# A change to a kernel

A Trainium2 kernel in raw Bass. Each change is traced through the code before it is run; then its result is given, and at the end why.

## The inputs

From the reference program:

~~~python
kernel_name = 'mk_gnn_ffn_d1_gnn_r8_753b46'
~~~

The reference program's inputs, by name, type and shape:

~~~text
x: float32 [6250, 256]
src: int32 [200000]
dst: int32 [200000]
L0_gnn_W_l: float32 [256, 256]
L0_gnn_b_l: float32 [256]
L0_gnn_W_r: float32 [256, 256]
L0_gnn_ln_gamma: float32 [256]
L0_gnn_ln_beta: float32 [256]
L0_ffn_gate_w: float32 [256, 8]
L0_ffn_gate_b: float32 [8]
L0_ffn_w1: float32 [8, 256, 1024]
L0_ffn_b1: float32 [8, 1024]
L0_ffn_w2: float32 [8, 1024, 256]
L0_ffn_b2: float32 [8, 256]
~~~

## The kernel

This version passes the check below. Parts that the changes do not touch are left out, as marked.

~~~python
import math
from contextlib import ExitStack
import concourse.bass as bass
from concourse import mybir
F32 = mybir.dt.float32
I32 = mybir.dt.int32
F16 = mybir.dt.float16
ALU = mybir.AluOpType
ACT = mybir.ActivationFunctionType
AX = mybir.AxisListType
P = 128
N, D = 6250, 256
E = 200000
X, F = 8, 1024
CAP = -(-5 * N // (4 * X))
EPS = 1e-5
NT = -(-N // P)
# ... lines 18 to 20 left out
ROW = D + 4
PROB, TOKEN, RSTD, NMR = D, D + 1, D + 2, D + 3
NOBODY = 1 << 20
G = 8
# ... lines 25 to 31 left out
RSQRT_GUESS = 0x5F3759DF
SCALE = 4096.0
COUNT_SCALE = 16.0
# ... lines 35 to 46 stand in the diff
    m = expected(lo, hi)
    return math.ceil((m + 4 * math.sqrt(m)) / P)
GROUP_CHUNKS = [[chunks_for(t * P + q * GD, t * P + (q + 1) * GD) for q in range(TG)] for t in range(T)]
TILE_CHUNKS = [sum(c) for c in GROUP_CHUNKS]
TILE_COL = [sum(TILE_CHUNKS[:t]) for t in range(T + 1)]
COUNT_COLS = TILE_COL[T]
GATHER_CHUNKS = [chunks_for(t * P, (t + 1) * P) for t in range(T, NT)]
GATHER_COL = [sum(GATHER_CHUNKS[:u]) for u in range(NT - T + 1)]
GATHER_COLS = GATHER_COL[NT - T]
CAPS = [c for tile in GROUP_CHUNKS for c in tile] + GATHER_CHUNKS
# ... lines 57 to 66 stand in the diff
SLOTS = 6
ONEHOTS = 3
BLOCKS = -(-GATHER_COLS // COLS)
COUNT_BANKS = 4
TILE_OF = [u for u, c in enumerate(GATHER_CHUNKS) for _ in range(c)]
ROW_EDGES = 200
EDGE_ROWS = E // ROW_EDGES
EP = 125
EN = E // EP
# ... lines 76 to 86 stand in the diff
        dense = range(0)
        if t:
            turn, turns = mine.index(k) - 1, len(mine) - 1
            dense = range(NT * turn // turns, NT * (turn + 1) // turns) if turn >= 0 else range(0)
        at += n * chunk + len(dense) * source
# ... lines 92 to 101 left out
    while j < BLOCKS:
        out.append((None, T - 1, range(0), [j]))
        j += 1
    return out
STEPS = steps()
DENSE_DONE = {t: s for s, (_, t, dense, _) in enumerate(STEPS) if NT - 1 in dense}
# ... lines 108 to 114 stand in the diff
TAKE_DENSE, TAKE_TILE = {}, {}
for t_, s_ in DENSE_DONE.items():
    TAKE_DENSE.setdefault(min(max(s_ + 2, KEEP_STEP), len(STEPS) - 1), []).append(t_)
for u_, s_ in enumerate(TILE_DONE):
    later = TILE_FIRST[u_ + 2] if u_ + 2 < NT - T else len(STEPS) - 1
    take = min(max(s_ + 2, KEEP_STEP), later)
    assert take >= KEEP_STEP
# ... lines 122 to 129 stand in the diff
OPEN_BATCHES = [sum(batch_end(i) is None for i in range(k + 1)) for k in range(len(BATCHES))]
OPEN_BLOCKS = [sum(block_end(i) is None for i in range(j + 1)) for j in range(BLOCKS)]
class Own:
    def __init__(self, eng, sem):
        self.eng, self.sem, self.n, self.off, self.per = eng, sem, 0, None, None
    def __call__(self, ins):
        ins.then_inc(self.sem, 1)
        self.n += 1
        return ins
    def wait(self):
        self.eng.wait_ge(self.sem, self.n if self.off is None else self.off + self.n)
# ... lines 141 to 148 left out
def groups(eng, body, own=None, per=0):
# ... lines 150 to 157 left out
def staggered(eng, ahead, body, own=None, per=0):
# ... lines 159 to 172 left out
class Range:
# ... lines 174 to 176 left out
    def load(self, row):
        self.eng.load(self.regs, row)
        lo, hi = self.regs
        return (self.eng.snap(lo, min_val=0, max_val=NT - 1),
                self.eng.snap(hi, min_val=1, max_val=NT))
def gnn_moe(nc, x, src, dst, w_l, b_l, w_r, gamma, beta, gate_w, gate_b, w1, b1, w2, b2, out):
    ctx = ExitStack()
    with ctx:
        def sb(name, shape, dt=F32):
            return ctx.enter_context(nc.sbuf_tensor(name, shape, dt))
        def ps(name, shape):
            return ctx.enter_context(nc.psum_tensor(name, shape, F32))
        def sem(name):
            return ctx.enter_context(nc.semaphore(name))
        xn_table = nc.dram_tensor("xn_table", (N, 2 * D), F16).ap()
        slot_table = nc.dram_tensor("slot_table", (X * CAP, ROW), F32).ap()
# ... lines 193 to 198 stand in the diff
        rows_flat = sb("rows", [P, NT * ROW])
        rows = rows_flat[:, :].rearrange("p (t d) -> p t d", t=NT)
        counts = rows_flat[:, 0:NT * P].bitcast(F16).rearrange("p (b h d) -> p b h d", b=2, h=NT)
        hot = rows_flat[:, NT * P:NT * P + HOT_BATCHES * BATCH * HOT // 2].bitcast(F16).rearrange(
            "p (s w) -> p s w", w=HOT)
        assert NT * P + HOT_BATCHES * BATCH * HOT // 2 <= NT * ROW
# ... lines 205 to 207 left out
        sums_flat = sb("sums", [P, (NT + 1) * CNT])
        sums = sums_flat[:, CNT:].rearrange("p (t d) -> p t d", t=NT)
# ... lines 210 to 213 left out
        assert (2 * G + 2 * HALF) * D <= SLOTS * COLS * GROW // 2
        stage_flat = sb("stage", [P, 2 * G * ROW])
        stage = stage_flat[:, :].rearrange("p (b g d) -> p b g d", b=2, g=G)
        o = 0
        codes = stage_flat[:, o:o + COUNT_COLS].bitcast(I32)
# ... lines 219 to 242 stand in the diff
        ranges = sb("ranges", [EP, EN // ROW_EDGES, 2], I32)
        again = sb("again", [1, 1], I32)
        lanes_now = sb("lanes_now", [P, len(LARGE)])
        over_sb = sb("over", [P, 4])
# ... lines 247 to 272 left out
        var = sb("var", [P, G])
        rs2 = sb("rs", [P, 2, G])
        nt_ = sb("nt_", [P, G])
        nmr2 = sb("nmr", [P, 2, G])
        rs, nmr = rs2[:, 0, :], nmr2[:, 0, :]
# ... lines 278 to 286 stand in the diff
        o = 4 * EN
        firsts_wide = sums_flat[:, o:o + EDGE_ROWS]
# ... lines 289 to 305 stand in the diff
                "p (t e) -> p t e", e=X)
        picked, score, descend, before, place = (route(k) for k in range(5))
        notfirst = route(5).rearrange("p t e -> p (t e)").rearrange("p (e t) -> p e t", e=X)
        slot_ix = sb("slot_ix", [P, NT], I32)
        token_ix = sb("token_ix", [P, NT], I32)
# ... lines 311 to 333 left out
        pC = [pH[0], pH[1], pT[0], pT[1]]
        pD, pB, pA = pR[0], pR[1], [pS, pG]
        x_in = [sem(f"x_in{g}") for g in range(len(GROUPS))]
# ... lines 337 to 344 stand in the diff
        norm_found, xn_ready, high_ready, pieces_ready, xs_ready, xn_stored, transposed0, xT_sb0, r_ps0, r_sb0 = (
            sem(s) for s in ("norm_found", "xn_ready", "high_ready", "pieces_ready", "xs_ready", "xn_stored", "transposed0",
                             "xT_sb0", "r_ps0", "r_sb0"))
# ... lines 348 to 354 stand in the diff
        gathered = [sem(f"gathered{s}") for s in range(SLOTS)]
        onehot_ready, block_summed, gather_summed, gather_taken, sums_cleared = (sem(s) for s in (
            "onehot_ready", "block_summed", "gather_summed", "gather_taken", "sums_cleared"))
        over_found, over_ps, again_ready = sem("over_found"), sem("over_ps"), sem("again_ready")
        fb_in, fb_gathered, fb_hot_ready, fb_summed, fb_taken, fb_done, general_over = (sem(s) for s in (
            "fb_in", "fb_gathered", "fb_hot_ready", "fb_summed", "fb_taken", "fb_done", "general_over"))
        w_l_in, back, group_back = sem("w_l_in"), sem("back"), sem("group_back")
        sums_ready, mean_ready, xT_ps2, xT_sb2, f_ps, g_sb, x1_ready, x1_stored, x2_ready, gT_ps, gT_sb, gate_ps, gate_sb = (
            sem(s) for s in ("sums_ready", "mean_ready", "xT_ps2", "xT_sb2", "f_ps", "g_sb", "x1_ready", "x1_stored",
                             "x2_ready", "gT_ps", "gT_sb", "gate_ps", "gate_sb"))
        shifted, exped, picked_ready, counts_ps, slots_ready, dispatched = (sem(s) for s in (
            "shifted", "exped", "picked_ready", "counts_ps", "slots_ready", "dispatched"))
        weights_in = [sem(f"weights_in{b}") for b in range(2)]
        rows_in = [sem(f"rows_in{b}") for b in range(2)]
        in_normed, inT_ps, inT_sb, hid_ps, hid_sb, y_ps, y_taken, y_ready = (sem(s) for s in (
            "in_normed", "inT_ps", "inT_sb", "hid_ps", "hid_sb", "y_ps", "y_taken", "y_ready"))
        b1_set = sem("b1_set")
        scattered = [sem(f"scattered{b}") for b in range(2)]
        scatter_claimed, final_free = sem("scatter_claimed"), sem("final_free")
# ... lines 374 to 379 left out
        def block_free(eng, j):
            u = block_end(j)
            if u is None:
                eng.wait_ge(block_summed, OPEN_BLOCKS[j])
# ... lines 384 to 390 stand in the diff
            edges = dst.rearrange("(p n) -> p n", p=EP)
            sp.dma_start(dst_i.bitcast(I32), edges).then_inc(dst_in, 16)
            sp.dma_start(src_i.bitcast(I32), src.rearrange("(p n) -> p n", p=EP)).then_inc(src_in, 16)
            def load_x(g):
# ... lines 395 to 400 stand in the diff
            sp.wait_ge(firsts_made, 1)
# ... lines 402 to 407 stand in the diff
            sp.wait_ge(codes_made, 1)
            sp.dma_start(code_table.rearrange("(p n) -> p n", p=EP), code_i.bitcast(I32)).then_inc(code_stored, 16)
            for g in range(4, 6):
                load_x(g)
            sp.wait_ge(tail_cleared, 1)
# ... lines 413 to 430 stand in the diff
                c, at = GATHER_CHUNKS[u], GATHER_COL[u]
                first = sp.snap(start[0], min_val=0, max_val=E - P * c)
                for ix, of in ((src_ix, src), (dst_ix, dst)):
                    sp.dma_start(ix[:, at:at + c], of[bass.ds(first, P * c)].rearrange("(p c) -> p c", p=P)
                                 ).then_inc(gather_ix_in[k], 16)
            def store_xn(g):
                t0, nt = GROUPS[g]
                sp.wait_ge(pieces_ready, t0 + nt)
                if nt == G:
                    sp.dma_start(xn_table[t0 * P:(t0 + G) * P, :].rearrange("(t p) d -> p t d", p=P),
                                 pieces[:, t0:t0 + G, 0:2 * D]).then_inc(xn_stored, 16)
# ... lines 442 to 444 left out
            for g, (t0, nt) in enumerate(GROUPS):
# ... lines 446 to 449 left out
                for b, h0 in enumerate(range(0, nt, HALF)):
                    n = min(HALF, nt - h0)
                    sp.wait_ge(res_biased, t0 + h0 + n)
# ... lines 453 to 468 stand in the diff
                         fill[:, :].unsqueeze(1).to_broadcast([P, full, ROW])).then_inc(table_filled, 16)
            sp.dma_start(slot_table[full * P:X * CAP, :], fill[0:X * CAP - full * P, :]).then_inc(table_filled, 16)
            sp.wait_ge(ranges_stored, 16)
            sp.wait_ge(again_ready, 1)
            rows_again = sp.value_load(again[0:1, 0:1], min_val=1, max_val=EDGE_ROWS)
# ... lines 474 to 479 left out
            sp.wait_ge(tile_summed, T)
            def load_back(t0, nt, b, g):
                at = bass.ds(t0, nt) if nt > 1 else slice(t0, t0 + 1)
                sp.dma_start(resid[:, at, :], res_table[:, at, :]).then_inc(back, 16)
                sp.dma_start(rows[:, at, 0:D], rows_table[:, at, :]).then_inc(back, 16)
# ... lines 485 to 487 left out
            def store_x1(t0, nt, b, g):
                sp.wait_ge(x1_ready, g + 1)
                if nt == G:
                    sp.dma_start(out[bass.ds(t0 * P, G * P), :].rearrange("(t p) d -> p t d", p=P),
                                 rows[:, bass.ds(t0, G), 0:D]).then_inc(x1_stored, 16)
# ... lines 493 to 500 left out
            def load_rows(e, b):
                first = e * CAP
# ... lines 503 to 506 left out
                sp.dma_start(slot_rows[b][0:TOK_LAST, TOK_TILES - 1, :],
                             slot_table[bass.ds(first + full, TOK_LAST), :]).then_inc(rows_in[b], 16)
# ... lines 509 to 522 left out
        @block.gpsimd
        def _(pool):
# ... lines 525 to 537 stand in the diff
            nc.gpsimd.affine_select(out=ident[:, :], in_=ident[:, :], compare_op=ALU.not_equal, fill=1.0, base=0,
# ... lines 539 to 551 stand in the diff
                           allow_small_or_imprecise_dtypes=True).then_inc(pool_consts, 1)
            nc.gpsimd.iota(key16[:, :].rearrange("p (h d) -> p h d", d=GD), [[1, NT], [NT, GD]], base=0,
                           channel_multiplier=0, allow_small_or_imprecise_dtypes=True).then_inc(pool_consts, 1)
            nc.gpsimd.iota(tile_base[:, :], [[P, NT]], base=0, channel_multiplier=0,
                           allow_small_or_imprecise_dtypes=True).then_inc(pool_consts, 1)
            nc.gpsimd.iota(token_ix[:, :], [[P, NT]], base=0, channel_multiplier=1).then_inc(pool_consts, 1)
            for k, pattern in enumerate(PATTERNS):
                at, q = PATTERN_COL[k], 0
                while q < TG:
                    c = pattern[q]
                    n = next((m for m in range(q, TG) if pattern[m] != c), TG) - q
                    own(nc.gpsimd.iota(bases[:, at:at + n * c].rearrange("p (n c) -> p n c", c=c), [[NT, n], [0, c]],
                                       base=NT * q, channel_multiplier=0, allow_small_or_imprecise_dtypes=True))
                    at, q = at + n * c, q + n
# ... lines 566 to 569 left out
            nc.gpsimd.memset(fill[:, TOKEN:TOKEN + 1].bitcast(I32), NOBODY).then_inc(fill_ready, 1)
# ... lines 571 to 633 left out
        def _(pe):
            def transpose_rows(at, of, n, ready, at_rows=P):
                for k in range(DK):
                    last = nc.tensor.transpose(at[:, k * P:k * P + n], of[0:n, k * P:(k + 1) * P], ident[0:n, 0:n])
                return last.then_inc(ready, 1)
            pe.wait_ge(pool_consts, POOL_CONSTS)
# ... lines 640 to 642 left out
            for g, (t0, nt) in enumerate(GROUPS):
                for j in range(nt + 1):
# ... lines 645 to 648 left out
                    if j > 0:
# ... lines 650 to 652 left out
                        for k in range(DK):
                            done = nc.tensor.matmul(pR[c][:, 0:D], xT[:, c, k * P:(k + 1) * P], w_r_sb[:, k, :],
                                                    start=(k == 0), stop=(k == DK - 1))
                        done.then_inc(r_ps0, 1)
            def count_batch(s):
                t, c0, n = BATCHES[s]
# ... lines 659 to 672 stand in the diff
            def sum_sources(t, sources):
# ... lines 674 to 680 stand in the diff
                    nc.tensor.matmul(pD[:, 0:CNT], of, pieces[:, h, D:D + CNT], start=first, stop=False)
                    done = nc.tensor.matmul(pD[:, 0:D], of, pieces[:, h, 0:D], start=False, stop=last)
                    if last:
                        done.then_inc(tile_summed, 1)
            def sum_block(j):
                pe.wait_ge(gathered[j % SLOTS], 16 * (GATHER_COLS - j * COLS if j == BLOCKS - 1 else COLS)
                           + 16 * COLS * (j // SLOTS))
                pe.wait_ge(onehot_ready, j + 1)
                for k in range(j * COLS, min((j + 1) * COLS, GATHER_COLS)):
                    u = TILE_OF[k]
                    first, last = k == GATHER_COL[u], k == GATHER_COL[u + 1] - 1
                    of, rows_in_slot = onehot[:, j % ONEHOTS, k % COLS, :], gath[:, (j % SLOTS) * COLS + k % COLS, :]
# ... lines 693 to 695 left out
                    done = nc.tensor.matmul(pA[u % 2][:, 0:D], of, rows_in_slot[:, 0:D], start=False, stop=last)
                    if last:
                        done.then_inc(gather_summed, 1)
                    elif k % COLS == COLS - 1:
                        done.then_inc(block_summed, 1)
            def general():
# ... lines 702 to 706 left out
                with pe.Fori(0, rows_again) as j:
# ... lines 708 to 710 left out
                    with pe.Fori(*tiles.load(fb_range)):
                        pe.reg_add(item, item, 1)
                        pe.wait_ge(fb_hot_ready, pe.snap(item))
                        for c in range(FB_COLS):
                            nc.tensor.matmul(pB[:, 0:CNT], fb_hot[:, c, :], fb_gath[:, c, D:D + CNT],
                                             start=(c == 0), stop=False)
                            last = nc.tensor.matmul(pB[:, 0:D], fb_hot[:, c, :], fb_gath[:, c, 0:D],
# ... lines 718 to 752 left out
            def gate2(t0, nt, b, g):
                for j in range(nt + 1):
# ... lines 755 to 758 left out
                    if j > 0:
# ... lines 760 to 762 left out
                        for k in range(DK):
                            last = nc.tensor.matmul(pG[:, (j - 1) * X:j * X], x2T[:, (j - 1) % 2, k * P:(k + 1) * P],
# ... lines 765 to 777 left out
            def two_experts(i, last):
                for b in range(2):
# ... lines 780 to 782 left out
                    for h, (c0, cn) in enumerate(HALVES):
                        for f in range(FK):
                            u = h * FK + f
                            pe.wait_ge(hid_sb, i * (4 * FK) + b * 2 * FK + u + 1)
                            for k in range(DK):
                                done = nc.tensor.matmul(pH[u % 2][:, 0:cn], w1_sb[b][:, k, f * P:(f + 1) * P],
                                                        inT[:, k, c0:c0 + cn], start=(k == 0), stop=(k == DK - 1))
                            done.then_inc(hid_ps, 1)
                    for m in range(TOK_TILES):
# ... lines 792 to 799 left out
                        for f in range(FK):
                            done = nc.tensor.matmul(pR[m % 2][0:n, 0:D], hidden[:, f, m * P:m * P + n],
# ... lines 802 to 809 left out
        def _(act):
# ... lines 811 to 846 left out
                        nc.scalar.copy(res_stage[:, (j - 1) // HALF, (j - 1) % HALF, :],
                                       pR[(j - 1) % 2][:, 0:D]).then_inc(r_sb0, 1)
# ... lines 849 to 859 stand in the diff
                    else:
# ... lines 861 to 867 stand in the diff
            nc.scalar.copy(sums_flat[:, :], fill[:, 0:1].to_broadcast([P, (NT + 1) * CNT])).then_inc(sums_cleared, 1)
            for t in range(T):
# ... lines 870 to 935 left out
        def _(dve):
# ... lines 937 to 993 left out
            nc.vector.tensor_scalar(ranges[:, :, 1], ranges[:, :, 1], 1.0, None, ALU.add).then_inc(ranges_found, 1)
            def stats(g):
# ... lines 996 to 999 left out
                nc.vector.engine_nop().then_inc(norm_found, 1)
            def add_xn(g):
# ... lines 1002 to 1004 left out
                nc.vector.tensor_tensor(v, v, xn_stage[:, g % 2, 0:nt, :], ALU.add).then_inc(xs_ready, 1)
                dve.wait_ge(high_ready, g + 1)
# ... lines 1007 to 1019 stand in the diff
            nc.vector.tensor_copy(row_ix[:, :], row_found[:, 1, :]).then_inc(rows_found, 1)
            stats(1)
            dve.wait_ge(row_edges_in, 16 * ROUNDS)
            below_rows = below[:, 0:ROUNDS * ROW_EDGES].rearrange("p (r n) -> p r n", r=ROUNDS)
            own(nc.vector.tensor_tensor(below_rows, row_edges[:, :, :],
                                        thresholds[:, :].unsqueeze(2).to_broadcast([P, ROUNDS, ROW_EDGES]), ALU.is_lt))
# ... lines 1026 to 1049 stand in the diff
                t, c0, _ = BATCHES[k]
                n, b = min(PART, TILE_CHUNKS[t] - c0), PARTS.index(k) % 2
# ... lines 1052 to 1059 stand in the diff
                own(nc.vector.tensor_copy(lane_dup[:, b, 0:n, :], lane_i.bitcast(I32).unsqueeze(2).to_broadcast([P, n, 4])))
                own(nc.vector.tensor_scalar(key_f, key_i.bitcast(I32), KEY_UNIT, -float(t * TG * NT), ALU.mult, ALU.add))
                own.wait()
                own(nc.vector.tensor_tensor(key_dup[:, b, 0:n, :], key_f.unsqueeze(2).to_broadcast([P, n, 4]),
                                            bases[:, base:base + n].unsqueeze(2).to_broadcast([P, n, 4]), ALU.subtract))
                own.wait()
            PARTS = [k for k, (_, c0, _) in enumerate(BATCHES) if c0 % PART == 0]
            def one_hots(k):
                t, c0, n = BATCHES[k]
# ... lines 1069 to 1071 left out
                at = (k % HOT_BATCHES) * BATCH
                if k >= HOT_BATCHES:
                    batch_free(dve, k - HOT_BATCHES)
                for v, like, of, w in ((hot[:, at:at + n, 0:P], lane16, lane_dup, P), (hot[:, at:at + n, P:HOT], key16, key_dup, GW)):
                    done = nc.vector.tensor_tensor(
# ... lines 1077 to 1079 left out
                done.then_inc(hots_ready, 1)
            def gather_hots(j):
# ... lines 1082 to 1084 left out
                while k0 < k1:
                    u = TILE_OF[k0]
                    c, n = k0 - GATHER_COL[u], min(k1, GATHER_COL[u + 1]) - k0
                    if c == 0:
                        dve.wait_ge(gather_ix_in[0 if u < 3 else 1], 16 * 2 * (3 if u < 3 else NT - T - 3))
# ... lines 1090 to 1095 left out
                    done = nc.vector.tensor_tensor(
                        onehot[:, j % ONEHOTS, k0 % COLS:k0 % COLS + n, :].rearrange("p n (a b) -> p n a b", b=4),
                        lane16[:, :].rearrange("p (a b) -> p a b", b=4).unsqueeze(1).to_broadcast([P, n, P // 4, 4]),
                        rel_dup[:, u % 2, c:c + n, :].unsqueeze(2).to_broadcast([P, n, P // 4, 4]), ALU.is_equal)
                    k0 += n
                done.then_inc(onehot_ready, 1)
# ... lines 1102 to 1108 stand in the diff
                nc.vector.tensor_reduce(over_sb[:, 0:1], over_sb[:, 1:4], AX.X, ALU.max).then_inc(over_found, 1)
            def find_keep():
                dve.wait_ge(over_ps, 1)
# ... lines 1112 to 1118 left out
                nc.vector.engine_nop().then_inc(again_ready, 1)
                dve.wait_ge(sums_cleared, 1)
            def take_dense(t):
                dve.wait_ge(tile_summed, t + 1)
                nc.vector.scalar_tensor_tensor(sums[:, t, :], pD[:, 0:CNT], flags[:, 2:3], sums[:, t, :],
                                               ALU.mult, ALU.add).then_inc(dense_taken, 1)
            def take_tile(u):
                dve.wait_ge(gather_summed, u + 1)
                nc.vector.scalar_tensor_tensor(sums[:, T + u, :], pA[u % 2][:, 0:CNT], flags[:, 1:2], sums[:, T + u, :],
                                               ALU.mult, ALU.add).then_inc(gather_taken, 1)
# ... lines 1129 to 1317 left out
~~~

## The check

Each version is built for the chip and then run in the instruction-level simulator with its race detector on. The run must end, and the outputs must be finite and agree with the reference within bounds. A version can fail by a data race, a semaphore race, a deadlock, NaN or inf, wrong values, a read of memory that it has not written, or a refusal by the build. The simulator fills memory that was never written with NaN and refuses most reads of bytes that still belong to an earlier tile.

## Change 1, to the kernel above

~~~diff
--- before.py
+++ after.py
@@ -35,12 +35,14 @@
 MOST = 2048.0
 CNT = D + 1
 GROW = 2 * D + 2
-T = 24
-GD = 8
+T = 28
+GD = 4
 TG = P // GD
 GW = GD * NT
 NG = T * TG
-KEY_UNIT = 1.0 / GD
+PAIR = 2
+PG = TG // PAIR
+KEY_UNIT = 1.0 / 8
 def expected(lo, hi):
     return E * (math.sqrt(min(hi, N) / N) - math.sqrt(min(lo, N) / N))
 def chunks_for(lo, hi):
@@ -57,10 +59,11 @@
 NCAP = len(CAPS)
 PATTERNS = sorted(set(map(tuple, GROUP_CHUNKS)), reverse=True)
 PATTERN_COL = [sum(sum(p) for p in PATTERNS[:k]) for k in range(len(PATTERNS) + 1)]
-LARGE = [q for q in range(TG) if GROUP_CHUNKS[0][q] * P > MOST]
+PAIR_CHUNKS = [[sum(c[q * PAIR:(q + 1) * PAIR]) for q in range(PG)] for c in GROUP_CHUNKS]
+LARGE = [q for q in range(PG) if max(GROUP_CHUNKS[0][q * PAIR:(q + 1) * PAIR]) * P > MOST]
 assert LARGE == list(range(len(LARGE))) and max(c for tile in GROUP_CHUNKS[1:] for c in tile) * P <= MOST
 BATCH = 8
-HOT_BATCHES = 3
+HOT_BATCHES = 4
 HOT = P + GW
 PART = 8 * BATCH
 COLS = 4
@@ -76,11 +79,11 @@
 ROUNDS = -(-(NCAP + 1) // P)
 FB_COLS = 2
 FB_P = ROW_EDGES // FB_COLS
-assert EDGE_ROWS * ROW_EDGES == E == EP * EN and EN % ROW_EDGES == 0 and NG % (32 * ROUNDS) == 0
+assert EDGE_ROWS * ROW_EDGES == E == EP * EN and EN % ROW_EDGES == 0 and NCAP <= (P - 1) * ROUNDS
 BATCHES = [(t, c0, min(BATCH, TILE_CHUNKS[t] - c0)) for t in range(T) for c0 in range(0, TILE_CHUNKS[t], BATCH)]
 CHUNK_GROUP = [[q for q in range(TG) for _ in range(GROUP_CHUNKS[t][q])] for t in range(T)]
 def steps():
-    chunk, source, gathered, pace, lag = 0.20, 0.23, 0.24, 5.1, 2
+    chunk, source, gathered, pace, lag = 0.12, 0.23, 0.24, 6.0, 2
     out, at, j = [], 0.0, 0
     for k, (t, c0, n) in enumerate(BATCHES):
         mine = [i for i, b in enumerate(BATCHES) if b[0] == t]
@@ -108,7 +111,7 @@
 BLOCK_STEP = {j: s for s, (_, _, _, blocks) in enumerate(STEPS) for j in blocks}
 TILE_FIRST = [BLOCK_STEP[GATHER_COL[u] // COLS] for u in range(NT - T)]
 TILE_DONE = [BLOCK_STEP[(GATHER_COL[u + 1] - 1) // COLS] for u in range(NT - T)]
-LARGE_STEP = max(k for k, (t, c0, _) in enumerate(BATCHES) if t == 0 and c0 < sum(GROUP_CHUNKS[0][q] for q in LARGE))
+LARGE_STEP = max(k for k, (t, c0, _) in enumerate(BATCHES) if t == 0 and c0 < sum(PAIR_CHUNKS[0][q] for q in LARGE))
 OVER_STEP, OVER_PE_STEP, KEEP_STEP = LARGE_STEP + 3, LARGE_STEP + 4, LARGE_STEP + 6
 GENERAL_STEP = next(k for k, b in enumerate(BATCHES) if b[0] == 6)
 GENERAL_BLOCK = sum(len(s[3]) for s in STEPS[:GENERAL_STEP]) + 2
@@ -122,8 +125,8 @@
     TAKE_TILE.setdefault(take, []).append(u_)
 def batch_end(k):
     t, c0, n = BATCHES[k]
-    q = CHUNK_GROUP[t][c0 + n - 1]
-    return t * TG + q if c0 + n == TILE_CHUNKS[t] or CHUNK_GROUP[t][c0 + n] != q else None
+    q = CHUNK_GROUP[t][c0 + n - 1] // PAIR
+    return t * PG + q if c0 + n == TILE_CHUNKS[t] or CHUNK_GROUP[t][c0 + n] // PAIR != q else None
 def block_end(j):
     k = min((j + 1) * COLS, GATHER_COLS) - 1
     return TILE_OF[k] if k + 1 == GATHER_COLS or TILE_OF[k + 1] != TILE_OF[k] else None
@@ -193,6 +196,8 @@
         code_table = nc.dram_tensor("code_table", (E,), I32).ap()
         first_table = nc.dram_tensor("first_table", (EDGE_ROWS,), F32).ap()
         start_table = nc.dram_tensor("start_table", (ROUNDS * P,), I32).ap()
+        load_table = nc.dram_tensor("load_table", (ROUNDS * P,), I32).ap()
+        room_table = nc.dram_tensor("room_table", (ROUNDS * P,), F32).ap()
         range_table = nc.dram_tensor("range_table", (EDGE_ROWS, 2), I32).ap()
         rows_table = nc.dram_tensor("rows_table", (P, NT, D), F32).ap()
         res_table = nc.dram_tensor("res_table", (P, NT, D), F32).ap()
@@ -219,24 +224,27 @@
         o += COUNT_COLS
         src_ix = stage_flat[:, o:o + GATHER_COLS].bitcast(I32)
         o += GATHER_COLS
-        dst_ix = stage_flat[:, o:o + GATHER_COLS].bitcast(I32)
-        o += GATHER_COLS
-        decoded = [stage_flat[:, o + k * PART:o + (k + 1) * PART] for k in range(3)]
-        o += 3 * PART
         bases = stage_flat[:, o:o + PATTERN_COL[-1] // 2 + 1].bitcast(F16)
         o += PATTERN_COL[-1] // 2 + 1
+        start_row = stage_flat[0:1, o:o + NCAP].bitcast(I32)
+        o += NCAP
+        assert o <= 2 * G * ROW, o
+        o = NT * P + HOT_BATCHES * BATCH * HOT // 2
+        decoded = [rows_flat[:, o + k * PART:o + (k + 1) * PART] for k in range(3)]
+        o += 3 * PART
         lane_dup, key_dup, rel_dup = (
-            stage_flat[:, a:a + 4 * n].bitcast(F16).rearrange("p (b n k) -> p b n k", b=2, k=4)
+            rows_flat[:, a:a + 4 * n].bitcast(F16).rearrange("p (b n k) -> p b n k", b=2, k=4)
             for a, n in ((o, PART), (o + 4 * PART, PART), (o + 8 * PART, max(GATHER_CHUNKS))))
-        o += 8 * PART + 4 * max(GATHER_CHUNKS)
-        assert o <= 2 * G * ROW, o
+        assert o + 8 * PART + 4 * max(GATHER_CHUNKS) <= NT * ROW
         onehot = sb("onehot", [P, ONEHOTS, COLS, P], F16)
         lane16 = sb("lane16", [P, P], F16)
         key16 = sb("key16", [P, GW], F16)
         thresholds = sb("thresholds", [P, ROUNDS])
-        row_found = sb("row_found", [P, 5, ROUNDS])
+        row_found = sb("row_found", [P, 6, ROUNDS])
         row_ix = sb("row_ix", [P, ROUNDS], I32)
-        starts = sb("starts", [P, ROUNDS], I32)
+        starts = sb("starts", [P, 2, ROUNDS], I32)
+        next_start = sb("next_start", [P, ROUNDS], I32)
+        room = sb("room", [P, ROUNDS])
         next_first = sb("next_first", [EP, 2], I32)
         firsts = sb("firsts", [EP, EN // ROW_EDGES])
         ranges_f = sb("ranges_f", [EP, EN // ROW_EDGES, 2])
@@ -278,9 +286,8 @@
         rdeg = sb("rdeg", [P, NT])
         routing = sb("routing", [P, NT * X + 6 * NT])
         logits = routing[:, 0:NT * X].rearrange("p (t e) -> p t e", e=X)
+        dst_ix = routing[:, 0:GATHER_COLS].bitcast(I32)
         small = routing[:, NT * X:].rearrange("p (k t) -> p k t", k=6)
-        start_row = routing[0:1, 0:ROUNDS * P].bitcast(I32)
-        assert ROUNDS * P <= NT * X + 6 * NT
         fill = sb("fill", [P, ROW])
         o = 0
         dst_i, src_i, code_i, bad = (sums_flat[0:EP, k * EN:(k + 1) * EN] for k in range(4))
@@ -289,17 +296,15 @@
         row_edges = sums_flat[:, o + EDGE_ROWS:o + EDGE_ROWS + ROUNDS * ROW_EDGES].bitcast(I32).rearrange(
             "p (r n) -> p r n", r=ROUNDS)
         o += EDGE_ROWS + ROUNDS * ROW_EDGES
-        below = sums_flat[:, o:o + EDGE_ROWS]
-        o += EDGE_ROWS
+        below = sums_flat[:, o:o + max(EDGE_ROWS, ROUNDS * ROW_EDGES)]
+        o += max(EDGE_ROWS, ROUNDS * ROW_EDGES)
         w_r_sb = sums_flat[:, o:o + DK * D].rearrange("p (k d) -> p k d", k=DK)
         o += DK * D
         b_l_sb = sums_flat[:, o:o + D]
         beta_sb = sums_flat[:, o + D:o + 2 * D]
         o += 2 * D
-        room_row = sums_flat[0:1, o:o + NCAP]
-        o += NCAP
         assert o <= (NT + 1) * CNT, o
-        latest_row, found_row, gap_row = (bad[0:1, k * 512:k * 512 + NCAP + 1] for k in range(3))
+        room_row = bad[0:1, 0:ROUNDS * P]
         n8 = NT * X
         def route(k):
             return stage_flat[:, k * n8:(k + 1) * n8].rearrange(
@@ -337,8 +342,8 @@
         dst_in, src_in, next_in, codes_made, code_stored, firsts_made, firsts_stored, firsts_in, rows_found, row_edges_in = (
             sem(s) for s in ("dst_in", "src_in", "next_in", "codes_made", "code_stored", "firsts_made", "firsts_stored",
                              "firsts_in", "rows_found", "row_edges_in"))
-        last_set, starts_found, starts_stored, starts_in, starts_ready, ranges_found, ranges_stored = (sem(s) for s in (
-            "last_set", "starts_found", "starts_stored", "starts_in", "starts_ready", "ranges_found", "ranges_stored"))
+        room_set, room_stored, room_in, last_set, starts_found, starts_stored, loads_stored, next_start_in, starts_ready, ranges_found, ranges_stored = (sem(s) for s in (
+            "room_set", "room_stored", "room_in", "last_set", "starts_found", "starts_stored", "loads_stored", "next_start_in", "starts_ready", "ranges_found", "ranges_stored"))
         consts_in, b1_in, table_filled, fill_ready, tail_cleared, pool_consts, pool_step, dve_step = (sem(s) for s in (
             "consts_in", "b1_in", "table_filled", "fill_ready", "tail_cleared", "pool_consts", "pool_step", "dve_step"))
         pe_passed, dve_passed, act_passed = sem("pe_passed"), sem("dve_passed"), sem("act_passed")
@@ -348,7 +353,7 @@
         r_biased, res_biased, rows_spilled, b1T_ps, b1T_sb, keys_set, ones_set = (sem(s) for s in (
             "r_biased", "res_biased", "rows_spilled", "b1T_ps", "b1T_sb", "keys_set", "ones_set"))
         res_spilled = [sem(f"res_spilled{b}") for b in range(2)]
-        codes_in = [sem(f"codes_in{k}") for k in range(3)]
+        codes_in = [sem(f"codes_in{t}") for t in range(T)]
         gather_ix_in = [sem(f"gather_ix_in{k}") for k in range(2)]
         hots_ready, hots_used, counts_ps1, counts_taken, tile_summed, dense_taken = (sem(s) for s in (
             "hots_ready", "hots_used", "counts_ps1", "counts_taken", "tile_summed", "dense_taken"))
@@ -384,7 +389,7 @@
             else:
                 eng.wait_ge(gather_summed, u + 1)
         CONSTS = 5 * 16
-        POOL_CONSTS = 9
+        POOL_CONSTS = 8
         block = ctx.enter_context(nc.Block())
         @block.sync
         def _(sp):
@@ -395,6 +400,8 @@
                 sp.dma_start(rows[:, g * G:(g + 1) * G, 0:D],
                              x[g * G * P:(g + 1) * G * P, :].rearrange("(t p) d -> p t d", p=P)).then_inc(x_in[g], 16)
             load_x(0)
+            sp.wait_ge(room_set, 1)
+            sp.dma_start(room_table.rearrange("(a n) -> a n", a=1), room_row).then_inc(room_stored, 16)
             sp.wait_ge(last_set, 1)
             sp.dma_start(next_first[0:EP - 1, :], edges[1:EP, 0:2]).then_inc(next_in, 16)
             load_x(1)
@@ -402,6 +409,8 @@
             sp.dma_start(first_table.rearrange("(p n) -> p n", p=EP), firsts[:, :]).then_inc(firsts_stored, 16)
             for g in range(2, 4):
                 load_x(g)
+            sp.wait_ge(room_stored, 16)
+            sp.dma_start(room[:, :], room_table.rearrange("(p r) -> p r", p=P)).then_inc(room_in, 16)
             sp.wait_ge(firsts_stored, 16)
             sp.dma_start(firsts_wide, first_table.rearrange("(a n) -> a n", a=1).to_broadcast([P, EDGE_ROWS])
                          ).then_inc(firsts_in, 16)
@@ -413,18 +422,23 @@
             sp.dma_start(rows[0:LAST, NT - 1, 0:D], x[(NT - 1) * P:N, :]).then_inc(x_in[6], 16)
             sp.wait_ge(ranges_found, 1)
             sp.dma_start(range_table.rearrange("(p n) w -> p n w", p=EP), ranges[:, :, :]).then_inc(ranges_stored, 16)
-            sp.wait_ge(starts_found, 1)
-            sp.dma_start(start_table.rearrange("(p r) -> p r", p=P), starts[:, :]).then_inc(starts_stored, 16)
+            sp.wait_ge(starts_found, 2)
+            sp.dma_start(start_table.rearrange("(p r) -> p r", p=P), starts[:, 0, :]).then_inc(starts_stored, 16)
+            sp.dma_start(load_table.rearrange("(p r) -> p r", p=P), starts[:, 1, :]).then_inc(loads_stored, 16)
+            sp.wait_ge(loads_stored, 16)
+            sp.dma_start(start_row, load_table[0:NCAP].rearrange("(a c) -> a c", a=1)).then_inc(starts_ready, 16)
             sp.wait_ge(starts_stored, 16)
-            sp.dma_start(start_row, start_table.rearrange("(a c) -> a c", a=1)).then_inc(starts_in, 16)
-            start = [sp.alloc_register(f"sp_start{q}") for q in range(TG)]
-            def count_codes(t, k):
-                sp.load(start, start_row[0:1, t * TG:(t + 1) * TG])
+            sp.dma_start(next_start[0:P - 1, :], start_table[1:1 + (P - 1) * ROUNDS].rearrange("(p r) -> p r", p=P - 1)
+                         ).then_inc(next_start_in, 16)
+            start = [sp.alloc_register(f"sp_start{q}") for q in range(16)]
+            def count_codes(t):
                 at = TILE_COL[t]
                 for q, c in enumerate(GROUP_CHUNKS[t]):
-                    first = sp.snap(start[q], min_val=0, max_val=E - P * c)
+                    if q % 16 == 0:
+                        sp.load(start, start_row[0:1, t * TG + q:t * TG + q + 16])
+                    first = sp.snap(start[q % 16], min_val=0, max_val=E - P * c)
                     sp.dma_start(codes[:, at:at + c], code_table[bass.ds(first, P * c)].rearrange("(p c) -> p c", p=P)
-                                 ).then_inc(codes_in[k], 16)
+                                 ).then_inc(codes_in[t], 16)
                     at += c
             def gather_ixs(u, k):
                 sp.load(start[0:1], start_row[0:1, NG + u:NG + u + 1])
@@ -453,16 +467,16 @@
                     sp.dma_start(res_table[:, t0 + h0:t0 + h0 + n, :], res_stage[:, b, 0:n, :]).then_inc(res_spilled[b], 16)
                 if g == 2:
                     sp.wait_ge(code_stored, 16)
-                    sp.wait_ge(starts_ready, 1)
-                    count_codes(0, 0)
+                    sp.wait_ge(starts_ready, 16)
+                    count_codes(0)
                     for u in range(3):
                         gather_ixs(u, 0)
             for t in range(1, 4):
-                count_codes(t, 1)
+                count_codes(t)
             for u in range(3, NT - T):
                 gather_ixs(u, 1)
             for t in range(4, T):
-                count_codes(t, 2)
+                count_codes(t)
             sp.wait_ge(fill_ready, 1)
             full = X * CAP // P
             sp.dma_start(slot_table[0:full * P, :].rearrange("(p t) d -> p t d", p=P),
@@ -525,13 +539,18 @@
             own = Own(pool, pool_step)
             nc.gpsimd.memset(rows[:, NT - 1, :], 0.0).then_inc(tail_cleared, 1)
             pool.wait_ge(tail_cleared, 1)
-            some = NG // ROUNDS
-            own(nc.gpsimd.iota(thresholds[:, :], [[GD, ROUNDS]], base=0, channel_multiplier=GD * ROUNDS,
-                               allow_small_or_imprecise_dtypes=True))
-            own.wait()
-            own(nc.gpsimd.iota(thresholds[some:P, :], [[P, ROUNDS]], base=T * P, channel_multiplier=P * ROUNDS,
-                               allow_small_or_imprecise_dtypes=True))
-            own.wait()
+            nc.gpsimd.iota(thresholds[:, :], [[GD, ROUNDS]], base=0, channel_multiplier=GD * ROUNDS,
+                           allow_small_or_imprecise_dtypes=True).then_inc(pool_consts, 1)
+            nc.gpsimd.iota(row_found[:, 0, :], [[P, ROUNDS]], base=T * P - NG * P, channel_multiplier=P * ROUNDS,
+                           allow_small_or_imprecise_dtypes=True).then_inc(pool_consts, 1)
+            k = 0
+            while k < ROUNDS * P:
+                c = CAPS[k] if k < NCAP else 0
+                n = next((m for m in range(k, NCAP) if CAPS[m] != c), NCAP if k < NCAP else ROUNDS * P) - k
+                own(nc.gpsimd.memset(room_row[:, k:k + n], float(P * c)))
+                k += n
+            own.wait()
+            nc.gpsimd.engine_nop().then_inc(room_set, 1)
             own(nc.gpsimd.memset(ones[:, :], 1.0))
             own(nc.gpsimd.memset(ident[:, :], 0.0))
             own.wait()
@@ -539,13 +558,6 @@
                                     pattern=[[-1, P]], channel_multiplier=1).then_inc(pool_consts, 1)
             nc.gpsimd.affine_select(out=upper[:, :], in_=ones[:, :], compare_op=ALU.is_ge, fill=0.0, base=0,
                                     pattern=[[1, P]], channel_multiplier=-1).then_inc(pool_consts, 1)
-            k = 0
-            while k < NCAP:
-                n = next((m for m in range(k, NCAP) if CAPS[m] != CAPS[k]), NCAP) - k
-                own(nc.gpsimd.memset(room_row[:, k:k + n], float(P * CAPS[k])))
-                k += n
-            own.wait()
-            nc.gpsimd.engine_nop().then_inc(pool_consts, 2)
             nc.gpsimd.iota(lane[:, :], [[1, P]], base=0, channel_multiplier=0,
                            allow_small_or_imprecise_dtypes=True).then_inc(pool_consts, 1)
             nc.gpsimd.iota(lane16[:, :], [[1, P]], base=0, channel_multiplier=0,
@@ -659,14 +671,15 @@
                 pe.wait_ge(hots_ready, s + 1)
                 for c in range(n):
                     q = CHUNK_GROUP[t][c0 + c]
-                    g = t * TG + q
-                    first, last = CHUNK_GROUP[t].index(q) == c0 + c, c0 + c + 1 == CHUNK_GROUP[t].index(q) + GROUP_CHUNKS[t][q]
+                    g, half = t * PG + q // PAIR, q % PAIR
+                    start = CHUNK_GROUP[t].index(q)
+                    first, last = start == c0 + c, c0 + c + 1 == start + GROUP_CHUNKS[t][q]
                     slot = (s % HOT_BATCHES) * BATCH + c
-                    if first and g >= COUNT_BANKS:
+                    if first and half == 0 and g >= COUNT_BANKS:
                         pe.wait_ge(counts_taken, g - COUNT_BANKS + 1)
-                    done = nc.tensor.matmul(pC[g % COUNT_BANKS][:, 0:GW], hot[:, slot, 0:P], hot[:, slot, P:HOT],
-                                            start=first, stop=last)
-                    if last:
+                    done = nc.tensor.matmul(pC[g % COUNT_BANKS][:, half * GW:(half + 1) * GW], hot[:, slot, 0:P],
+                                            hot[:, slot, P:HOT], start=first, stop=last)
+                    if last and half == PAIR - 1:
                         done.then_inc(counts_ps1, 1)
                     elif c == n - 1:
                         done.then_inc(hots_used, 1)
@@ -674,7 +687,7 @@
                 for h in sources:
                     first, last = h == 0, h == NT - 1
                     if first:
-                        pe.wait_ge(counts_taken, (t + 1) * TG)
+                        pe.wait_ge(counts_taken, (t + 1) * PG)
                         if t > 0:
                             pe.wait_ge(dense_taken, t)
                     of = counts[:, t % 2, h, :]
@@ -849,11 +862,11 @@
             def take_counts(t):
                 if t >= 2:
                     act.wait_ge(tile_summed, t - 1)
-                for q in range(TG):
-                    g = t * TG + q
+                for q in range(PG):
+                    g = t * PG + q
                     act.wait_ge(counts_ps1, g + 1)
-                    at = counts[:, t % 2, :, q * GD:(q + 1) * GD]
-                    of = pC[g % COUNT_BANKS][:, 0:GW].rearrange("p (h d) -> p h d", d=GD)
+                    at = counts[:, t % 2, :, q * PAIR * GD:(q + 1) * PAIR * GD].rearrange("p h (g d) -> p h g d", g=PAIR)
+                    of = pC[g % COUNT_BANKS][:, 0:PAIR * GW].rearrange("p (g h d) -> p h g d", g=PAIR, d=GD)
                     if t == 0 and q in LARGE:
                         nc.scalar.activation(at, of, ACT.Copy, scale=1.0 / COUNT_SCALE, accum_out=lanes_now[:, q:q + 1]
                                              ).then_inc(counts_taken, 1)
@@ -861,7 +874,8 @@
                         nc.scalar.activation(at, of, ACT.Copy, scale=1.0 / COUNT_SCALE).then_inc(counts_taken, 1)
             act.wait_ge(rows_spilled, 16 * len(GROUPS))
             act.wait_ge(res_biased, NT)
-            act.wait_ge(starts_ready, 1)
+            act.wait_ge(starts_found, 2)
+            act.wait_ge(room_stored, 16)
             act.wait_ge(code_stored, 16)
             act.wait_ge(ranges_stored, 16)
             act.wait_ge(fill_ready, 1)
@@ -1007,13 +1021,14 @@
                 nc.vector.scalar_tensor_tensor(pieces[:, t0:t0 + nt, D:2 * D], xn_stage[:, g % 2, 0:nt, :], SCALE,
                                                pieces[:, t0:t0 + nt, 0:D], ALU.mult, ALU.subtract
                                                ).then_inc(pieces_ready, nt)
+            dve.wait_ge(pool_consts, POOL_CONSTS)
+            own(nc.vector.tensor_tensor(thresholds[:, :], thresholds[:, :], row_found[:, 0, :], ALU.max))
             stats(0)
-            dve.wait_ge(pool_consts, POOL_CONSTS)
             dve.wait_ge(firsts_in, 16)
             for r in range(ROUNDS):
-                own(nc.vector.tensor_scalar(below, firsts_wide, thresholds[:, r:r + 1], None, ALU.is_lt))
-                own.wait()
-                own(nc.vector.tensor_reduce(row_found[:, 0, r:r + 1], below, AX.X, ALU.add))
+                own(nc.vector.tensor_scalar(below[:, 0:EDGE_ROWS], firsts_wide, thresholds[:, r:r + 1], None, ALU.is_lt))
+                own.wait()
+                own(nc.vector.tensor_reduce(row_found[:, 0, r:r + 1], below[:, 0:EDGE_ROWS], AX.X, ALU.add))
                 own.wait()
             own(nc.vector.tensor_scalar(row_found[:, 1, :], row_found[:, 0, :], -1.0, 0.0, ALU.add, ALU.max))
             own.wait()
@@ -1026,24 +1041,26 @@
             own.wait()
             own(nc.vector.tensor_reduce(row_found[:, 2, :], below_rows, AX.X, ALU.add))
             own.wait()
-            nc.vector.scalar_tensor_tensor(starts[:, :], row_found[:, 1, :], float(ROW_EDGES), row_found[:, 2, :],
-                                           ALU.mult, ALU.add).then_inc(starts_found, 1)
+            dve.wait_ge(room_in, 16)
+            own(nc.vector.scalar_tensor_tensor(row_found[:, 3, :], row_found[:, 1, :], float(ROW_EDGES), row_found[:, 2, :],
+                                               ALU.mult, ALU.add))
+            own(nc.vector.tensor_scalar(row_found[:, 4, :], room[:, :], -1.0, float(E), ALU.mult, ALU.add))
+            own.wait()
+            nc.vector.tensor_copy(starts[:, 0, :], row_found[:, 3, :]).then_inc(starts_found, 1)
+            nc.vector.tensor_tensor(starts[:, 1, :], row_found[:, 3, :], row_found[:, 4, :], ALU.min
+                                    ).then_inc(starts_found, 1)
             add_xn(0)
-            dve.wait_ge(starts_in, 16)
-            own(nc.vector.tensor_copy(found_row, start_row[:, 0:NCAP + 1]))
-            own(nc.vector.tensor_scalar(latest_row[:, 0:NCAP], room_row, -1.0, float(E), ALU.mult, ALU.add))
-            own.wait()
-            own(nc.vector.tensor_tensor(gap_row[:, 0:NCAP], found_row[:, 1:NCAP + 1], found_row[:, 0:NCAP], ALU.subtract))
-            own.wait()
-            own(nc.vector.tensor_tensor(gap_row[:, 0:NCAP], gap_row[:, 0:NCAP], room_row, ALU.subtract))
-            nc.vector.tensor_tensor(start_row[:, 0:NCAP], found_row[:, 0:NCAP], latest_row[:, 0:NCAP], ALU.min
-                                    ).then_inc(starts_ready, 1)
-            own.wait()
-            own(nc.vector.tensor_reduce(over_sb[0:1, 2:3], gap_row[:, 0:NCAP], AX.X, ALU.max))
             for g in range(1, len(GROUPS)):
                 if g + 1 < len(GROUPS):
                     stats(g + 1)
                 add_xn(g)
+            dve.wait_ge(next_start_in, 16)
+            own(nc.vector.tensor_tensor(row_found[0:P - 1, 5, :], next_start[0:P - 1, :], row_found[0:P - 1, 3, :], ALU.subtract))
+            own.wait()
+            own(nc.vector.tensor_tensor(row_found[0:P - 1, 5, :], row_found[0:P - 1, 5, :], room[0:P - 1, :], ALU.subtract))
+            own.wait()
+            own(nc.vector.tensor_reduce(over_sb[0:P - 1, 2:3], row_found[0:P - 1, 5, :], AX.X, ALU.max))
+            own(nc.vector.tensor_scalar(bases[:, :], bases[:, :], 0.5, None, ALU.mult))
             own(nc.vector.tensor_scalar(key16[:, :], key16[:, :], KEY_UNIT, None, ALU.mult))
             own.wait()
             def decode(k):
@@ -1052,8 +1069,7 @@
                 at = TILE_COL[t] + c0
                 base = PATTERN_COL[PATTERNS.index(tuple(GROUP_CHUNKS[t]))] + c0
                 lane_i, key_i, key_f = (v[:, 0:n] for v in decoded)
-                dve.wait_ge(codes_in[0 if t == 0 else 1 if t < 4 else 2],
-                            16 * TG * (1 if t == 0 else 3 if t < 4 else T - 4))
+                dve.wait_ge(codes_in[t], 16 * TG)
                 own(nc.vector.tensor_scalar(lane_i.bitcast(I32), codes[:, at:at + n], P - 1, None, ALU.bitwise_and))
                 own(nc.vector.tensor_scalar(key_i.bitcast(I32), codes[:, at:at + n], 7, None, ALU.logical_shift_right))
                 own.wait()
@@ -1102,7 +1118,7 @@
             def find_over():
                 dve.wait_ge(counts_taken, len(LARGE))
                 own(nc.vector.tensor_reduce(over_sb[:, 3:4], lanes_now[:, :], AX.X, ALU.max))
-                own(nc.vector.tensor_scalar(over_sb[0:1, 2:3], over_sb[0:1, 2:3], 0.0, None, ALU.is_gt))
+                own(nc.vector.tensor_scalar(over_sb[:, 2:3], over_sb[:, 2:3], 0.0, None, ALU.is_gt))
                 own.wait()
                 own(nc.vector.tensor_scalar(over_sb[:, 3:4], over_sb[:, 3:4], MOST / COUNT_SCALE, None, ALU.is_gt))
                 own.wait()
~~~

### Trace

1. Hunks in order.
- Constants: T=28, GD=4, TG=32, GW=4·49=196, NG=896, PAIR=2, PG=16, KEY_UNIT fixed at 1/8.
- PAIR_CHUNKS, LARGE per pair, HOT_BATCHES=4.
- New NCAP assert and pacing numbers; LARGE_STEP and `batch_end` per pair.
- New DRAM tables load_table and room_table.
- `decoded` and the dup buffers move to rows_flat; start_row moves to stage_flat; row_found has 6 rows; starts is two-plane; next_start and room are added.
- dst_ix moves to routing; `below` widens; room_row moves into `bad`.
- Semaphores room_set, room_stored, room_in, loads_stored, next_start_in; codes_in per tile.
- POOL_CONSTS 9 to 8.
- SP: room round trip, two start stores, next_start load, registers loaded 16 at a time.
- Pool: iotas into thresholds and row_found, room_row memsets.
- PE: two groups per bank. ACT: copies by pair and new waits.
- DVE: max of thresholds, new starts, gaps after add_xn, `bases` halved, decode wait, over_sb on all partitions.

2. Sizes. NT=49, so NCAP=896+21=917 and ROUNDS=ceil(918/128)=8. The assert asks 917 ≤ 127·8=1016, which holds. In sums_flat, o goes 6400, 9000, 10600, 11112, 11624, under 50·257=12850. ROUNDS·ROW_EDGES=1600 fits `below`. room_row needs 1024 of the 1600 columns of `bad`.

3. Thresholds. Column k=8p+r gets 4k from the first iota and 28·128−896·128+128k from the second. At k=0 the max takes 0; at k=896 both are 3584; at k=916 the second gives 6144. At k=917 it gives 6272, above every destination, so the start is E. The thresholds are right. The max is followed by stats(0), whose body is left out, before the first scalar read; its waits cannot be quoted.

4. Pool constants. thresholds 1, row_found 1, two affine_selects 2, lane 1, lane16 1, key16 1, tile_base 1, token_ix 1 add up to 9 if each visible `then_inc(pool_consts, 1)` counts. The old list had 2 selects, the nop worth 2, lane, lane16, key16, tile_base and token_ix, also 9 with the constant 9. Can the new wait pass one early at 8? The lane16 increment stands in the gap between the printed fragments: the diff's last context line opens lane16 and the kernel then prints `allow_small_or_imprecise_dtypes=True).then_inc(pool_consts, 1)`, which closes it. The old total is therefore 2+2+1+1+1+1+1=9 and the new one 2+2+1+1+1+1+1=9.

5. The consequence of that one: is there a read which 8 does not cover? Pool issues in order and token_ix is the ninth. By the Trainium skill's GPSIMD page the Q7 cores run on independently, but completion joins all eight, so a count of 8 normally covers the first eight. token_ix is needed only at dispatch, far later. An orderless ninth increment is at most a detector matter and weaker than a certain fault.

6. room_row. Pool memsets it, `own.wait()` and the nop increment room_set; SP waits 1 and stores; the reload waits `room_stored, 16`; DVE waits `room_in, 16`. Does another writer of `bad` cross this? The uses of `bad` in lines 937 to 993 are left out, so a race there is possible but not shown. ACT's later clearing of sums_flat waits for room_stored and `starts_found, 2`.

7. Starts. row_found rows 3 and 4 are computed, waited for, and both planes written; SP waits starts_found 2. load_table and start_table are each stored and reloaded behind the full 16, which the DMA page requires. next_start reads elements 1 to 1016, so partition p column r holds start k+1 for k=8p+r. Partition 127 is excluded in each gap instruction. For k≥917 room is 0 and both starts are E, so the gap is 0. over_sb partition 127 column 2 is read now; the passing code's reduction over `over_sb[:, 1:4]` already read it, so the buffer was set in the left-out lines.

8. PSUM. Half 0 uses columns 0 to 195 and half 1 columns 196 to 391, inside a 512-word bank. Half 1's start clears the bank's bits, but half 0's group has ended and keeps its data, as the PSUM page states. The take waits for g+1 pairs; reuse at g=4 waits counts_taken 1. dense sources wait (t+1)·16. hots_used is skipped only on batches that end a pair, and `batch_end` agrees. For a batch ending half 0 at c==n−1, the elif increments hots_used and batch_end returns None. That closes.

9. SP registers. At q=0 and q=16, 16 values load from t·32+q; codes_in[t] receives 32 increments of 16, and decode waits 16·32=512.

10. `bases[:, :]` is 2·(PATTERN_COL[-1]//2+1) halves wide, one or two more than the iotas write. The added halving reads that tail. Lines 566 to 569 are left out, so whether something fills it cannot be seen. If nothing does, the simulator meets an unwritten read there; no one-hot uses that tail.

11. Key units, with numbers. key16 is (h+49d)/8, so one group of 4 destinations spans 196/8=24.5. bases is 49q, halved to 24.5q: consistent. A tile of 32 groups then spans 32·24.5=784. The unchanged decode line subtracts `-float(t * TG * NT)`, that is t·32·49=1568t.

12. Was this line right before? KEY_UNIT=1/8, GD=8, TG=16: group span 49, tile span 784, subtracted 784t. Now the per-tile step is 784 still, but 1568 is subtracted. Tile 0 is right. At t=1, an edge of group 0 with true relative key 3 yields 3−784=−781. key_dup holds −781, and `is_equal` against key16, whose values run 0 to 24.375, never matches. At t=27 the error is 21168. The codes are made in left-out, unchanged lines, so nothing there adapts.

13. Follow it on. For t=1 to 27 the key half of every one-hot is zero, so count matmuls give zero, counts are zero, and pD is zero for sums and degree. The overflow test takes no counts from tiles 1 to 27 (it uses tile 0's lanes_now, the gaps and column 1 of `over_sb`), so no fallback to the general path triggers. Tokens 128 to 3583 get no neighbour mean: finite and plainly wrong.

14. Weighing. The wrong tile offset is certain on every schedule. The halved tail of `bases` could be met earlier as an unwritten read, and `bad` could race, but both lean on unseen lines. The forecast is finite outputs that miss the reference.

Verdict before the run: it gives wrong values (chance of passing: 4 in 100).

### Result

The version failed with a data race.

~~~text
RaceCondition: Single-core race (core 0)
WRITE(sums) without proper synchronization with prior op READ(sums) that updates room_stored to 16, but this WRITE only waited on room_stored >= 0. The prior op is SDMA packets on HWDGE queue of SP (qSPDynamicHW) engines 0 (#3 on engine 0).
Prior Instruction I-56 :  SP DMACopy wait:S[room_set]>=1 out=[dt.float32@room_table_set:[[1024, 1], [1, 1024]]] in=[dt.float32@sums_set+4800:[[12850, 1], [1, 1024]]] queue=qSPDynamicHW mode=Copy oob_is_err=True cce_op=AluOpType.bypass single_packet=False ant_dge_precooked=True  update:S[room_stored]+=16
Current Instruction I-17792 : DVE TensorTensor out=[dt.float32@sums_set+4800:[[12850, 125], [1, 1599]]] in=[dt.int32@sums_set+1:[[12850, 125], [1, 1599]], dt.int32@sums_set:[[12850, 125], [1, 1599]]] op=AluOpType.is_lt  update:S[dve_step]++1
~~~

## Trying a fix

Step 6 left the race on `bad` open, and the message shows it. SP's I-56 reads `room_row` at sums+4800, the start of `bad`; DVE's I-17792 writes the same bytes over 125 partitions and waited only for `room_stored >= 0`. The change put `room_row` inside `bad`. Room values need bytes that no early DVE result uses: the `sums_flat` tail, as before, takes columns 11624 to 12648 of 12850, and ACT's clearing already waits for `room_stored`. Three further slips are mended. Step 12's `-float(t * TG * NT)` doubles the tile offset. Step 4 counts nine `pool_consts` increments, yet `POOL_CONSTS` is 8, so `token_ix` is uncovered. Step 10's halving reads a tail of `bases` that the iotas never write.

~~~diff
--- before.py
+++ after.py
@@ -304,6 +304,7 @@
         beta_sb = sums_flat[:, o + D:o + 2 * D]
         o += 2 * D
+        room_row = sums_flat[0:1, o:o + ROUNDS * P]
+        o += ROUNDS * P
         assert o <= (NT + 1) * CNT, o
-        room_row = bad[0:1, 0:ROUNDS * P]
         n8 = NT * X
         def route(k):
@@ -390,5 +391,5 @@
                 eng.wait_ge(gather_summed, u + 1)
         CONSTS = 5 * 16
-        POOL_CONSTS = 8
+        POOL_CONSTS = 9
         block = ctx.enter_context(nc.Block())
         @block.sync
@@ -1061,5 +1062,5 @@
             own.wait()
             own(nc.vector.tensor_reduce(over_sb[0:P - 1, 2:3], row_found[0:P - 1, 5, :], AX.X, ALU.max))
-            own(nc.vector.tensor_scalar(bases[:, :], bases[:, :], 0.5, None, ALU.mult))
+            own(nc.vector.tensor_scalar(bases[:, 0:PATTERN_COL[-1]], bases[:, 0:PATTERN_COL[-1]], 0.5, None, ALU.mult))
             own(nc.vector.tensor_scalar(key16[:, :], key16[:, :], KEY_UNIT, None, ALU.mult))
             own.wait()
@@ -1075,5 +1076,5 @@
                 own.wait()
                 own(nc.vector.tensor_copy(lane_dup[:, b, 0:n, :], lane_i.bitcast(I32).unsqueeze(2).to_broadcast([P, n, 4])))
-                own(nc.vector.tensor_scalar(key_f, key_i.bitcast(I32), KEY_UNIT, -float(t * TG * NT), ALU.mult, ALU.add))
+                own(nc.vector.tensor_scalar(key_f, key_i.bitcast(I32), KEY_UNIT, -float(t * P * NT) * KEY_UNIT, ALU.mult, ALU.add))
                 own.wait()
                 own(nc.vector.tensor_tensor(key_dup[:, b, 0:n, :], key_f.unsqueeze(2).to_broadcast([P, n, 4]),
~~~

The room store now reads bytes apart from `bad`, and the total of 12648 stays below 12850, so the named race closes. The tile offset becomes 784t, which matches the keys, and the ninth constant is awaited. The remaining risk lies in buffers the change moved: `decoded` and the dup buffers now share bytes with `rows`, and the waits that free `rows` for DVE, or announce `bases`, stand in left-out lines. A second race there is quite possible. Chance of passing: 50 in 100.

The patched version passed the check.

The check passes, with `room_row` apart from `bad`; the patched version was not run on a chip. The patch cures the race and keeps the pairing, the 4-wide groups and the 28 tiles. It gives up 1024 columns of spare `sums_flat`. The offset, `bases` and `POOL_CONSTS` hunks were not tested alone. "so `token_ix` is uncovered" leans on left-out readers: nine increments are counted, but no printed line shows a reader that needs the ninth, so that hunk may add order without need.

## Why change 1 failed

The message turns on this rule: a compute write over bytes that an SP DMA reads must be ordered after that DMA's completion, by the writer's own wait or through another engine that has waited. The DVE write itself stands in left-out lines; only the message shows it. `dve.wait_ge(room_in, 16)` stands much later in the DVE code and cannot order it. Before the change `room_row` had its own columns, and DVE used the scratch rows in `bad` only after `starts_in`.

A chip would be exposed as well. The Trainium skill's DMA page makes only the full completion count proof that a DMA is finished, and its overview says engines run independently. Comparison flags could reach `room_table` as room values and spoil the load clamp and the gaps (not run).

The trace in hindsight. Step 6 asked the right question, "Does another writer of `bad` cross this?", but left it at "possible but not shown"; the waits it had traced run only forward to `room_in` and to ACT. Step 14 then ranked the race below the offset fault, and its forecast of finite outputs from a finished run was wrong.

The printed code allowed more. `bad` is carved as a full `[EP, EN]` buffer beside `dst_i`, `src_i` and `code_i`, while its only printed uses were three short scratch rows, so an edge-wide writer was to be expected. `room_stored` is a new semaphore, and the diff adds no DVE line ahead of `dve.wait_ge(pool_consts, POOL_CONSTS)`. An unchanged early DVE write therefore could not wait for it, nor for `room_set`. SP itself waits for `room_stored` only after the `firsts_stored` DMA and the loads of groups 2 and 3 are issued, so that order reaches DVE through `firsts_in` or later signals, too late for this write.

Steps 11 to 13 found a second fault by arithmetic: 1568t is subtracted where 784t is needed. The patched version has `-float(t * P * NT) * KEY_UNIT`, which is 784t. Step 10's tail of `bases` is avoided there by the bound `0:PATTERN_COL[-1]`; whether it was unwritten is not shown. The race stopped the run before either could count. The `pool_consts` sum of 9 against a wait of 8 in steps 4 and 5 recounts correctly; the patched version waits for 9, and no run shows that 8 was a fault.

To carry over. When a change moves a buffer onto an existing scratch area and guards it with a new semaphore, check every engine that writes the old area: code the diff leaves untouched cannot wait on that semaphore itself, so its writes are safe only if something else, such as another wait or an explicit drain, orders them, before the buffer's first write or after its last read.
